# A change to a kernel

A Trainium2 kernel in raw Bass. Each change is traced through the code before it is run; then its result is given, and at the end why.

## The inputs

The reference program's inputs, by name, type and shape:

~~~text
x: float32 [8, 512, 256]
ctx_1024: float32 [8, 1024, 256]
mask_BxSxS2_bk0: bool [8, 512, 1024]
L0_xattn_w_q: float32 [256, 256]
L0_xattn_w_k: float32 [256, 256]
L0_xattn_w_v: float32 [256, 256]
L0_xattn_w_o: float32 [256, 256]
L0_ffn_w_router: float32 [256]
L0_ffn_W_qkv: float32 [768, 256]
L0_ffn_W_out: float32 [256, 256]
L0_ffn_g1: float32 [256]
L0_ffn_g2: float32 [256]
L0_ffn_W1: float32 [682, 256]
L0_ffn_W2: float32 [682, 256]
L0_ffn_W3: float32 [256, 682]
~~~

## The kernel

This version passes the check below. Parts that the changes do not touch are left out, as marked.

~~~python
from contextlib import ExitStack
import concourse.bass as bass
from concourse import mybir
P = 128
B = 8
S = 512
SK = 1024
D = 256
H = 16
HD = D // H
KC = D // P
QT = S // P
KT = SK // P
M2 = 2
H8 = H // M2
G = 4
HG = H // G
NPAIR = 6
K_PART = [0, 0, 0, 1, 1, 2]
Q_PART = [0, 1, 2, 0, 1, 0]
K_RUNS = [(0, 0, 3, 1), (1, 3, 2, 1), (2, 5, 1, 1)]
Q_RUNS = [(0, 0, 2, 3), (0, 5, 1, 1), (1, 1, 2, 3), (2, 2, 1, 1)]
N_RUNS = len(K_RUNS) + len(Q_RUNS)
ROW_MASK = NPAIR * HD
ROW_MAX = ROW_MASK + 1
ROWS = ROW_MAX + 3
CAP = 128
DFF = 682
FT = 6
BIG = 2.0 ** 30
SAFE = 60.0
LN_EPS = 1e-5
RMS_EPS = 1e-6
F32 = mybir.dt.float32
BF16 = mybir.dt.bfloat16
U8 = mybir.dt.uint8
I32 = mybir.dt.int32
ALU = mybir.AluOpType
ACT = mybir.ActivationFunctionType
AX = mybir.AxisListType
def take(eng, sem, n=1):
    eng.wait_ge(sem, n)
    eng.sem_inc(sem, -n)
def program(nc, io, out):
    dram = lambda name, shape, dt: nc.dram_tensor(name, shape, dt, kind="Internal").ap()
    ks_dram = dram("ks_scratch", (B, M2, ROWS, H8, SK), BF16)
    qs_dram = dram("qs_scratch", (B, M2, ROWS, H8, S), BF16)
    v_dram = dram("v_scratch", (B, SK, D), F32)
    mask_dram = dram("mask_scratch", (B, S, SK), BF16)
    with ExitStack() as top:
        sb = lambda name, shape, dt=F32: top.enter_context(nc.sbuf_tensor(name, shape, dt))
        bank = [top.enter_context(nc.psum_tensor(f"bank{i}", [P, 512], F32)) for i in range(4, 8)]
        pair_bank = [top.enter_context(nc.psum_tensor(f"pair_bank{i}", [P, 2, 512], F32)) for i in range(2)]
        banks8 = [pair_bank[0][:, 0], pair_bank[0][:, 1], pair_bank[1][:, 0], pair_bank[1][:, 1]] + [b[:] for b in bank]
        ident = sb("ident", [P, P])
        flags = sb("flags", [1, 2])
        flags_i = sb("flags_i", [1, 1], I32)
        project_phase(nc, top, io, ks_dram, qs_dram, v_dram, banks8, ident, flags, flags_i)
        maximum_phase(nc, top, io, ks_dram, qs_dram, mask_dram, pair_bank, bank, ident, flags_i)
        main_phase(nc, top, io, out, ks_dram, qs_dram, v_dram, mask_dram, pair_bank, bank, ident, flags_i)
def project_phase(nc, top, io, ks_dram, qs_dram, v_dram, banks, ident, flags, flags_i):
    with ExitStack() as ctx:
        sb = lambda name, shape, dt=F32: ctx.enter_context(nc.sbuf_tensor(name, shape, dt))
        sem = lambda name: top.enter_context(nc.semaphore(name))
        wq, wk, wv = (sb(n, [P, KC, D]) for n in ("wq_sb", "wk_sb", "wv_sb"))
        x_sb = [sb(f"x_in{i}", [P, QT, D]) for i in range(2)]
        ctx_sb = [sb(f"ctx_in{i}", [P, KC, SK]) for i in range(2)]
        mask_u8 = [sb(f"mask_in{i}", [P, QT, SK], U8) for i in range(2)]
        mask_bf = sb("mask_bf", [P, QT, SK], BF16)
        masked = sb("masked", [P, QT])
        ones_bf = sb("ones_bf", [P, 1], BF16)
        block_of = sb("block_of", [P, H8])
        stats = sb("stats", [P, QT, 6])
        mv = sb("mv", [P, QT, 2])
        veps = sb("veps", [P, QT])
        neg_half = sb("neg_half", [P, QT])
        rstd = sb("rstd", [P, QT])
        rn = sb("rn", [P, QT])
        has_key = sb("has_key", [P, QT])
        zeros_bf = sb("zeros_bf", [3, H8 * S], BF16)
        xn = sb("xn", [P, QT, D])
        xnT = sb("xnT", [P, KC, S])
        nf_row = sb("nf_row", [1, S], BF16)
        parts_q = [sb(f"parts_q{m}", [P, 3, S], BF16) for m in range(M2)]
        parts_k = [sb(f"parts_k{m}", [P, 3, SK], BF16) for m in range(M2)]
        rest = [sb(f"rest{i}", [P, 512]) for i in range(2)]
        v_sb = sb("v_sb", [P, KT, D])
        absmax = sb("absmax", [P, 6])
        ab = sb("ab", [P, M2])
        bound = sb("bound", [1, H])
        bound1 = sb("bound1", [1, 2])
        c_row = sb("c_row", [1, SK])
        c_tmp = sb("c_tmp", [1, SK])
        k_only = sb("k_only", [1, 2])
        k_row = sb("k_row", [1, SK], BF16)
        w_in, const_ready, const_ready_pe = sem("w_in"), sem("const_ready"), sem("const_ready_pe")
        x_in = [sem(f"x_in_s{i}") for i in range(2)]
        ctx_in = [sem(f"ctx_in_s{i}") for i in range(2)]
        mask_in = [sem(f"mask_in_s{i}") for i in range(2)]
        x_free, ctx_free, mask_free = sem("x_free"), sem("ctx_free"), sem("mask_free")
        var_ready, rstd_ready, masked_ready = sem("var_ready"), sem("rstd_ready"), sem("masked_ready")
        xn_ready, nf_t_ready = sem("xn_ready"), sem("nf_t_ready")
        xT_ready, xT_sb_ready = sem("xT_ready"), sem("xT_sb_ready")
        qk_ready, head_part_ready = sem("qk_ready"), sem("head_part_ready")
        rest_ready, rest_used = sem("rest_ready"), sem("rest_used")
        parts_ready = [sem(f"parts_ready{m}") for m in range(M2)]
        parts_stored = [sem(f"parts_stored{m}") for m in range(M2)]
        v_ready, v_sb_ready, v_stored = sem("v_ready"), sem("v_sb_ready"), sem("v_stored")
        c_ready, c_sb_ready = sem("c_ready"), sem("c_sb_ready")
        rows_ready, rows_stored = sem("rows_ready"), sem("rows_stored")
        ab_ready, bound_ready = sem("ab_ready"), sem("bound_ready")
        maskbf_free = sem("maskbf_free")
        bank_free = [sem(f"bank_free{i}") for i in range(8)]
        zeros_ready, zeros_stored = sem("zeros_ready"), sem("zeros_stored")
        USE = {"xT0": 0, "xT1": 1, "nf": 2, "q0": 3, "q1": 4, "k00": 5, "k01": 6, "k10": 7, "k11": 0,
               "v0": 1, "v1": 2, "v2": 3, "v3": 4, "c0": 5, "c1": 6, "bound": 7}
        qk_tiles = [("q", 0, 0), ("q", 1, 0), ("k", 0, 0), ("k", 0, 1), ("k", 1, 0), ("k", 1, 1)]
        tile_bank = lambda kind, m, half: banks[USE[f"q{m}" if kind == "q" else f"k{m}{half}"]]
        tile_free = lambda kind, m, half: bank_free[USE[f"q{m}" if kind == "q" else f"k{m}{half}"]]
        def part(kind, m, half, j):
            return parts_q[m][:, j, :] if kind == "q" else parts_k[m][:, j, half * 512:(half + 1) * 512]
        block = ctx.enter_context(nc.Block())
        @block.sync
        def _(sp):
            for w, src in ((wq, io["wqT"]), (wk, io["wkT"]), (wv, io["wvT"])):
                sp.dma_start(w[:], src.rearrange("(c p) n -> p c n", p=P)).then_inc(w_in, 16)
            take(sp, zeros_ready)
            for b in range(B):
                for m in range(M2):
                    sp.dma_start(qs_dram[b, m, ROW_MAX:ROWS].rearrange("r h k -> r (h k)"), zeros_bf[:]
                                 ).then_inc(zeros_stored, 16)
            def load(b, i):
                take(sp, x_free)
                sp.dma_start(x_sb[i][:], io["x"][b].rearrange("(t p) d -> p t d", p=P)).then_inc(x_in[i], 16)
                take(sp, mask_free)
                sp.dma_start(mask_u8[i][:], io["mask"][b].rearrange("(t p) k -> p t k", p=P)).then_inc(mask_in[i], 16)
                take(sp, ctx_free)
                sp.dma_start(ctx_sb[i][:], io["ctxT"][b].rearrange("(c p) k -> p c k", p=P)).then_inc(ctx_in[i], 16)
            def store(b):
                for m in range(M2):
                    take(sp, parts_ready[m], 3)
                    for parts, dst, runs in ((parts_q[m], qs_dram, Q_RUNS), (parts_k[m], ks_dram, K_RUNS)):
                        blocks = dst[b, m, 0:ROW_MASK].rearrange("(r d) h k -> (d h) r k", d=HD)
                        for j, r0, n, step in runs:
                            src = parts[:, j, :].unsqueeze(1)
                            sp.dma_start(blocks[:, r0:r0 + (n - 1) * step + 1:step, :],
                                         src.broadcast_to([P, n, src.shape[2]])).then_inc(parts_stored[m], 16)
                take(sp, v_sb_ready, 4)
                sp.dma_start(v_dram[b].rearrange("(t p) n -> p t n", p=P), v_sb[:]).then_inc(v_stored, 16)
                take(sp, rows_ready)
                for m in range(M2):
                    sp.dma_start(ks_dram[b, m, ROW_MASK], k_row[0:1, :].unsqueeze(1).broadcast_to([1, H8, SK])
                                 ).then_inc(rows_stored, 16)
                    sp.dma_start(qs_dram[b, m, ROW_MASK], nf_row[0:1, :].unsqueeze(1).broadcast_to([1, H8, S])
                                 ).then_inc(rows_stored, 16)
            load(0, 0)
            with sp.Fori(0, B - 2, 2) as b:
                for i in range(2):
                    load(b + i + 1, 1 - i)
                    store(b + i)
            load(B - 1, 1)
            store(B - 2)
            store(B - 1)
            sp.wait_ge(zeros_stored, 16 * B * M2)
        @block.gpsimd
        def _(pool):
            nc.gpsimd.memset(zeros_bf[:], 0.0).then_inc(zeros_ready, 1)
            nc.gpsimd.memset(ident[:], 0.0)
            nc.gpsimd.memset(ones_bf[:], 1.0)
            nc.gpsimd.memset(neg_half[:], -0.5)
            nc.gpsimd.memset(block_of[:], 0.0)
            nc.gpsimd.memset(flags[:], 0.0)
            pool.drain()
            nc.gpsimd.affine_select(out=ident[:], in_=ident[:], compare_op=ALU.not_equal, fill=1.0, base=0,
                                    pattern=[[-1, P]], channel_multiplier=1)
            for d in range(HD):
                last = nc.gpsimd.affine_select(out=block_of[:], in_=block_of[:], compare_op=ALU.not_equal, fill=1.0,
                                               base=-H8 * d, pattern=[[-1, H8]], channel_multiplier=1)
                pool.drain()
            pool.drain().then_inc(const_ready, 1)
            pool.drain().then_inc(const_ready_pe, 1)
            with pool.Fori(0, B) as b:
                take(pool, var_ready)
                nc.gpsimd.tensor_scalar(veps[:], mv[:, :, 1], LN_EPS, None, ALU.add)
                pool.drain()
                nc.gpsimd.tensor_tensor(rstd[:], veps[:], neg_half[:], ALU.pow).then_inc(rstd_ready, 1)
                for n, (kind, m, half) in enumerate(qk_tiles):
                    take(pool, rest_ready)
                    nc.gpsimd.tensor_copy(part(kind, m, half, 1), rest[n % 2][:])
                    pool.drain()
                    nc.gpsimd.tensor_tensor(part(kind, m, half, 2), rest[n % 2][:], part(kind, m, half, 1),
                                            ALU.subtract).then_inc(rest_used, 1)
                    pool.drain().then_inc(parts_ready[m], 1)
        @block.scalar
        def _(act):
            with act.Fori(0, B // 2) as bb:
                for i in range(2):
                    b = bb * 2 + i
                    take(act, mask_in[i], 16)
                    take(act, maskbf_free)
                    for t in range(QT):
                        nc.scalar.activation(mask_bf[:, t], mask_u8[i][:, t], ACT.Copy,
                                             accum_out=masked[:, t:t + 1])
                    act.drain().then_inc(mask_free, 1)
                    act.drain().then_inc(masked_ready, 1)
                    take(act, xT_ready, 2)
                    for kc in range(KC):
                        nc.scalar.activation(xnT[:, kc], banks[USE[f"xT{kc}"]], ACT.Copy
                                             ).then_inc(bank_free[USE[f"xT{kc}"]], 1)
                    act.drain().then_inc(xT_sb_ready, 1)
                    for n, (kind, m, half) in enumerate(qk_tiles):
                        take(act, qk_ready)
                        if kind == "q":
                            take(act, parts_stored[m], 16 * N_RUNS)
                        nc.scalar.activation(part(kind, m, half, 0), tile_bank(kind, m, half), ACT.Copy
                                             ).then_inc(head_part_ready, 1)
                    take(act, v_stored, 16)
                    for n in range(4):
                        take(act, v_ready)
                        nc.scalar.activation(v_sb[:, 2 * n:2 * n + 2, :], banks[USE[f"v{n}"]], ACT.Copy
                                             ).then_inc(bank_free[USE[f"v{n}"]], 1)
# ... lines 222 to 228 left out
        def _(dve):
# ... lines 230 to 240 left out
            take(dve, const_ready)
            with dve.Fori(0, B // 2) as bb:
                for i in range(2):
                    b = bb * 2 + i
# ... lines 245 to 289 left out
                    dve.drain().then_inc(rows_ready, 1)
                    nc.vector.tensor_scalar(bound1[0:1, 1:2], bound1[0:1, 0:1], SAFE * HD ** 0.5, None, ALU.is_le)
                    dve.drain()
                    nc.vector.tensor_scalar(bound1[0:1, 0:1], bound1[0:1, 1:2], -1.0, 1.0, ALU.mult, ALU.add)
# ... lines 294 to 303 left out
        def _(pe):
            take(pe, const_ready_pe)
            pe.wait_ge(w_in, 48)
            def use_bank(name):
                take(pe, bank_free[USE[name]])
                return banks[USE[name]]
            with pe.Fori(0, B // 2) as bb:
                for i in range(2):
                    take(pe, xn_ready)
# ... lines 313 to 354 left out
def maximum_phase(nc, top, io, ks_dram, qs_dram, mask_dram, pair_bank, bank, ident, flags_i):
    with ExitStack() as ctx:
        sb = lambda name, shape, dt=F32: ctx.enter_context(nc.sbuf_tensor(name, shape, dt))
        sem = lambda name: top.enter_context(nc.semaphore(name))
# ... lines 359 to 361 left out
        mask_bf = sb("max_mask_bf", [P, QT, SK], BF16)
        mask_fix = sb("max_mask_fix", [P, QT, SK], BF16)
        masked = sb("max_masked", [P, QT])
        has_key = sb("max_has_key", [P, QT])
# ... lines 366 to 372 left out
        lower_ready = sem("lower_ready")
        s_ready, s_read = [sem(f"ms_ready{i}") for i in range(2)], [sem(f"ms_read{i}") for i in range(2)]
        neg_ready, negT_ready = sem("neg_ready"), sem("negT_ready")
        parts_ready, parts_stored = sem("mparts_ready"), sem("mparts_stored")
        block = ctx.enter_context(nc.Block())
        @block.sync
        def _(sp):
            general = sp.value_load(flags_i[0:1, 0:1], min_val=0, max_val=1)
            with sp.If(general == 1):
                with sp.Fori(0, B) as b:
                    sp.dma_start(mask_u8[:], io["mask"][b].rearrange("(t p) k -> p t k", p=P)).then_inc(mask_in, 16)
                    take(sp, mask_done)
                    sp.dma_start(mask_dram[b].rearrange("(t p) k -> p t k", p=P), mask_fix[:]).then_inc(mask_stored, 16)
                    for m in range(M2):
                        sp.dma_start(ks[0:ROW_MAX], ks_dram[b, m, 0:ROW_MAX]).then_inc(qk_in, 16)
                        sp.dma_start(qs[0:ROW_MAX], qs_dram[b, m, 0:ROW_MAX]).then_inc(qk_in, 16)
                        take(sp, parts_ready)
                        sp.dma_start(qs_dram[b, m, ROW_MAX:ROWS].rearrange("r h k -> h r k"), parts[:]
                                     ).then_inc(parts_stored, 16)
                        take(sp, parts_stored, 16)
                    take(sp, mask_stored, 16)
        @block.vector
        def _(dve):
            general = dve.value_load(flags_i[0:1, 0:1], min_val=0, max_val=1)
            with dve.If(general == 1):
                nc.vector.tensor_scalar(lower[:], ident[:], -BIG, None, ALU.mult).then_inc(lower_ready, 1)
                dve.sem_inc(s_read[0], 1)
                dve.sem_inc(s_read[1], 1)
                with dve.Fori(0, B) as b:
                    take(dve, mask_in, 16)
                    nc.vector.tensor_copy(mask_bf[:], mask_u8[:])
                    dve.drain()
                    nc.vector.tensor_reduce(masked[:], mask_bf[:], op=ALU.add, axis=AX.X)
                    dve.drain()
                    nc.vector.tensor_scalar(has_key[:], masked[:], float(SK), None, ALU.is_lt)
                    dve.drain()
                    for t in range(QT):
                        nc.vector.tensor_scalar(mask_fix[:, t], mask_bf[:, t], has_key[:, t:t + 1], None, ALU.mult)
                    dve.drain().then_inc(mask_done, 1)
                    dve.sem_inc(mask_ready, 1)
                    for m in range(M2):
                        for h in range(H8):
                            for t in range(QT):
                                i = t % 2
                                take(dve, s_ready[i])
                                nc.vector.tensor_reduce(neg_max[:, t, h:h + 1], pair_bank[i][:], op=ALU.max, axis=AX.XY,
                                                        negate=True).then_inc(s_read[i], 1)
                        dve.drain().then_inc(neg_ready, 1)
                        take(dve, negT_ready)
                        neg_t = bank[0][0:H8, :]
                        nc.vector.tensor_copy(parts[:, 0], neg_t)
                        dve.drain()
                        nc.vector.tensor_tensor(rest[:], neg_t, parts[:, 0], ALU.subtract)
                        dve.drain()
                        nc.vector.tensor_copy(parts[:, 1], rest[:])
                        dve.drain()
                        nc.vector.tensor_tensor(parts[:, 2], rest[:], parts[:, 1], ALU.subtract)
                        dve.drain().then_inc(parts_ready, 1)
        @block.tensor
        def _(pe):
            general = pe.value_load(flags_i[0:1, 0:1], min_val=0, max_val=1)
            with pe.If(general == 1):
                take(pe, lower_ready)
                with pe.Fori(0, B) as b:
                    take(pe, mask_ready)
                    for m in range(M2):
                        take(pe, qk_in, 32)
                        for h in range(H8):
                            for t in range(QT):
                                i = t % 2
                                take(pe, s_read[i])
                                for e in range(2):
                                    cols = slice(e * 512, (e + 1) * 512)
                                    nc.tensor.matmul(pair_bank[i][:, e], qs[0:ROW_MAX, h, t * P:(t + 1) * P],
                                                     ks[0:ROW_MAX, h, cols], start=True, stop=False)
                                    last = nc.tensor.matmul(pair_bank[i][:, e], lower[:], mask_fix[:, t, cols],
                                                            start=False, stop=True)
                                last.then_inc(s_ready[i], 1)
                        take(pe, neg_ready)
                        for t in range(QT):
                            last = nc.tensor.transpose(bank[0][0:H8, t * P:(t + 1) * P], neg_max[:, t], ident[:])
                        last.then_inc(negT_ready, 1)
def main_phase(nc, top, io, out, ks_dram, qs_dram, v_dram, mask_dram, pair_bank, bank, ident, flags_i):
    o_bank, misc = bank[0:2], bank[2:4]
    with ExitStack() as ctx:
        sb = lambda name, shape, dt=F32: ctx.enter_context(nc.sbuf_tensor(name, shape, dt))
        sem = lambda name: top.enter_context(nc.semaphore(name))
        ks = sb("ks", [P, G, HG, SK], BF16)
        qs = sb("qs", [P, G, HG, S], BF16)
        v_in_sb = [sb(f"v_in_sb{i}", [P, KT, HG * HD]) for i in range(2)]
        va = sb("va", [P, KT, G, HG, 32])
        probs = [sb(f"probs{i}", [P, HG, S]) for i in range(2)]
        mask_fix = sb("mask_fix", [P, QT, SK], BF16)
        lower = sb("lower", [P, P], BF16)
        o_sb = sb("o_sb", [P, S])
        den = sb("den", [P, S])
        o_t = sb("o_t", [P, G, S])
        wo = sb("wo", [P, G, D])
        wqkv = sb("wqkv", [P, KC, 3 * D])
        wout = sb("wout", [P, KC, D])
        w1, w2 = (sb(n, [P, KC, FT * P]) for n in ("w1", "w2"))
        w3 = sb("w3", [P, FT, D])
        wr_b, g1_b, g2_b = (sb(n, [P, D]) for n in ("wr_b", "g1_b", "g2_b"))
        iota_r = sb("iota_r", [P, CAP])
        before = sb("before", [P, QT, S], BF16)
        block_of = sb("block_of2", [P, H8])
        causal = sb("causal", [P, CAP])
        neg_half = sb("neg_half2", [P, QT])
        x_sb = sb("x_sb", [P, QT, D])
        x1 = sb("x1", [P, QT, D])
        y = sb("y", [P, QT, D])
        out_sb = sb("out_sb", [P, QT, D])
        stats = sb("stats2", [P, QT, 6])
        mv = sb("mv2", [P, QT, 2])
        veps = sb("veps2", [P, QT])
        rstd = sb("rstd2", [P, QT])
        prod = sb("prod", [P, D])
        score = sb("score", [P, QT])
        ties = sb("ties", [P, S])
        ahead = sb("ahead", [P, S])
        rank = sb("rank", [P, QT])
        sel = sb("sel", [P, QT, CAP])
        sel_t = sb("sel_t", [P, S])
        x_sel = sb("x_sel", [P, D])
        square = sb("square", [P, D])
        ms = sb("ms", [P, 4])
        hid = sb("hid", [P, D])
        hid_t = sb("hid_t", [P, KC, CAP])
        q_t = sb("q_t", [P, KC, CAP])
        v_s = sb("v_s", [P, D])
        k_block = sb("k_block", [P, M2, H8, CAP])
        p_t = k_block[:].rearrange("p m h k -> p (m h) k")
        sc = sb("sc", [P, H, CAP])
        s_max = sb("s_max", [P, H])
        s_den = sb("s_den", [P, H])
        o_s = sb("o_s", [P, D])
        os_t = sb("os_t", [P, KC, CAP])
        att = sb("att", [P, D])
        r1 = sb("r1", [P, D])
        sig = sb("sig", [P, 3 * P])
        gate = sb("gate", [P, FT, P])
        delta = sb("delta", [P, D])
        w_zero, w_in, consts, lower_set = sem("w_zero"), sem("w2_in"), sem("consts"), sem("lower_set")
        rows_set, group_in = sem("rows_set"), [sem(f"group_in{g}") for g in range(G)]
        group_free, v_in, v_in_free = sem("group_free"), [sem(f"v_in{i}") for i in range(2)], sem("v_in_free")
        va_ready, va_free = sem("va_ready"), sem("va_free")
        maskfix_in, maskfix_free = sem("maskfix_in"), sem("maskfix_free")
        s_ready, s_read = [sem(f"s_ready{i}") for i in range(2)], [sem(f"s_read{i}") for i in range(2)]
        o_ready, o_free, ot_ready, ot_free = sem("o_ready"), sem("o_free"), sem("ot_ready"), sem("ot_free")
        misc_free = [sem(f"misc_free{i}") for i in range(2)]
        xres_in, xres_free = sem("xres_in"), sem("xres_free")
        wo_ready, var2_ready, rstd2_ready, y_ready = sem("wo_ready"), sem("var2_ready"), sem("rstd2_ready"), sem("y_ready")
        score_ready, spread_ready, sel_ready = sem("score_ready"), sem("spread_ready"), sem("sel_ready")
        base_ready = sem("base_ready")
        gather_ready, selT_ready, selT_sb = sem("gather_ready"), sem("selT_ready"), sem("selT_sb")
        ms_ready, rms_ready, hid_ready, hidT_ready, hidT_sb = (
            sem("ms_ready"), sem("rms_ready"), sem("hid_ready"), sem("hidT_ready"), sem("hidT_sb"))
        qv_ready, k_ready, qv_sb, kb_ready = sem("qv_ready"), sem("k_ready"), sem("qv_sb"), sem("kb_ready")
        sc_ready, scm_ready, p_ready, den_ready = sem("sc_ready"), sem("scm_ready"), sem("p_ready"), sem("p_sum")
        pT_ready, pT_sb, pv_ready, os_ready = sem("pT_ready"), sem("pT_sb"), sem("pv_ready"), sem("os_ready")
        osT_ready, osT_sb, att_ready = sem("osT_ready"), sem("osT_sb"), sem("att_ready")
        u_ready, w_ready, sig_ready, sig_used, gate_ready = (
            sem("u_ready"), sem("w_ready"), sem("sig_ready"), sem("sig_used"), sem("gate_ready"))
        ff_ready, delta_ready, scat_ready = sem("ff_ready"), sem("delta_ready"), sem("scat_ready")
        out_ready, out_stored = sem("out_ready"), sem("out_stored")
        block = ctx.enter_context(nc.Block())
        N_W = 4 + 1 + 1 + 1 + 1 + 2 + 3
        @block.sync
        def _(sp):
            general = sp.value_load(flags_i[0:1, 0:1], min_val=0, max_val=1)
            take(sp, w_zero)
            wo_rows = io["woT"].rearrange("(g j d) n -> j d g n", g=G, j=HG)
            for j in range(HG):
                sp.dma_start(wo[32 * j:32 * j + HD], wo_rows[j]).then_inc(w_in, 16)
            sp.dma_start(wqkv[:], io["wqkvT"].rearrange("(c p) n -> p c n", p=P)).then_inc(w_in, 16)
            sp.dma_start(wout[:], io["woutT"].rearrange("(c p) n -> p c n", p=P)).then_inc(w_in, 16)
            sp.dma_start(w1[:, :, 0:DFF], io["w1T"].rearrange("(c p) n -> p c n", p=P)).then_inc(w_in, 16)
            sp.dma_start(w2[:, :, 0:DFF], io["w2T"].rearrange("(c p) n -> p c n", p=P)).then_inc(w_in, 16)
            full = DFF // P
            sp.dma_start(w3[:, 0:full], io["w3T"][0:full * P].rearrange("(c p) n -> p c n", p=P)).then_inc(w_in, 16)
            sp.dma_start(w3[0:DFF - full * P, full], io["w3T"][full * P:DFF]).then_inc(w_in, 16)
            for dst, name in ((wr_b, "w_router"), (g1_b, "g1"), (g2_b, "g2")):
                sp.dma_start(dst[:], io[name].partition_broadcast(P)).then_inc(w_in, 16)
            take(sp, rows_set)
            def load(b):
                for g in range(G):
                    m, h0 = g // (G // M2), (g % (G // M2)) * HG
                    take(sp, group_free)
                    sp.dma_start(ks[0:ROW_MAX, g], ks_dram[b, m, 0:ROW_MAX, h0:h0 + HG, :]).then_inc(group_in[g], 16)
                    sp.dma_start(qs[0:ROWS, g], qs_dram[b, m, :, h0:h0 + HG, :]).then_inc(group_in[g], 16)
                    take(sp, v_in_free)
                    src = v_dram[b].rearrange("(t p) n -> p t n", p=P)[:, :, g * HG * HD:(g + 1) * HG * HD]
                    sp.dma_start(v_in_sb[g % 2][:], src).then_inc(v_in[g % 2], 16)
                with sp.If(general == 1):
                    take(sp, maskfix_free)
                    sp.dma_start(mask_fix[:], mask_dram[b].rearrange("(t p) k -> p t k", p=P)).then_inc(maskfix_in, 16)
                take(sp, xres_free)
                sp.dma_start(x_sb[:], io["x"][b].rearrange("(t p) d -> p t d", p=P)).then_inc(xres_in, 16)
            def store(b):
                take(sp, out_ready)
                sp.dma_start(out[b].rearrange("(t p) d -> p t d", p=P), out_sb[:]).then_inc(out_stored, 16)
            load(0)
            load(1)
            with sp.Fori(2, B) as b:
                load(b)
                store(b - 2)
            store(B - 2)
            store(B - 1)
            sp.wait_ge(out_stored, 16)
        @block.gpsimd
        def _(pool):
            nc.gpsimd.memset(wo[:], 0.0)
            for t in (w1, w2, w3):
                nc.gpsimd.memset(t[:], 0.0)
            pool.drain().then_inc(w_zero, 1)
            nc.gpsimd.memset(ks[ROW_MASK:ROWS], 1.0)
            pool.drain().then_inc(rows_set, 1)
            nc.gpsimd.memset(va[:].rearrange("p t g h c -> p (t g h) c")[:, :, HD:32], 1.0)
            nc.gpsimd.memset(neg_half[:], -0.5)
            nc.gpsimd.memset(before[:], 1.0)
            nc.gpsimd.memset(block_of[:], 1.0)
            nc.gpsimd.memset(causal[:], 0.0)
            nc.gpsimd.iota(iota_r[:], pattern=[[1, CAP]], base=0, channel_multiplier=0,
                           allow_small_or_imprecise_dtypes=True)
            pool.drain()
            for t in range(QT):
                nc.gpsimd.affine_select(out=before[:, t], in_=before[:, t], compare_op=ALU.is_gt, fill=0.0,
                                        base=t * P, pattern=[[-1, S]], channel_multiplier=1)
            nc.gpsimd.affine_select(out=block_of[:], in_=block_of[:], compare_op=ALU.is_ge, fill=0.0,
                                    base=0, pattern=[[-HD, H8]], channel_multiplier=1)
            nc.gpsimd.affine_select(out=causal[:], in_=causal[:], compare_op=ALU.is_ge, fill=-1e30,
                                    base=0, pattern=[[-1, CAP]], channel_multiplier=1)
            pool.drain()
            nc.gpsimd.affine_select(out=block_of[:], in_=block_of[:], compare_op=ALU.is_gt, fill=0.0,
                                    base=HD, pattern=[[HD, H8]], channel_multiplier=-1)
            pool.drain().then_inc(consts, 1)
            def spread_v(g):
                take(pool, v_in[g % 2], 16)
                take(pool, va_free)
                nc.gpsimd.tensor_copy(va[:, :, g, :, 0:HD], v_in_sb[g % 2][:].rearrange("p t (h d) -> p t h d", h=HG)
                                      ).then_inc(va_ready, 1)
                pool.drain().then_inc(v_in_free, 1)
            def rms(col):
                take(pool, ms_ready)
                nc.gpsimd.tensor_scalar(ms[:, col + 1:col + 2], ms[:, col:col + 1], 1.0 / D, RMS_EPS, ALU.mult, ALU.add)
                pool.drain()
                nc.gpsimd.tensor_tensor(ms[:, col:col + 1], ms[:, col + 1:col + 2], neg_half[:, 0:1], ALU.pow
                                        ).then_inc(rms_ready, 1)
            def norm_and_base():
                take(pool, var2_ready)
                nc.gpsimd.tensor_scalar(veps[:], mv[:, :, 1], LN_EPS, None, ALU.add)
                pool.drain()
                nc.gpsimd.tensor_tensor(rstd[:], veps[:], neg_half[:], ALU.pow).then_inc(rstd2_ready, 1)
                take(pool, y_ready)
                nc.gpsimd.tensor_tensor(x1[:], x1[:], y[:], ALU.add).then_inc(base_ready, 1)
            def batch(last):
                norm_and_base()
                spread_v(1)
                rms(0)
                spread_v(2)
                spread_v(3)
                rms(2)
                if not last:
                    spread_v(0)
            for g in range(G):
                spread_v(g)
            spread_v(0)
            with pool.Fori(1, B - 1) as b:
                batch(last=False)
            batch(last=True)
            norm_and_base()
            rms(0)
            rms(2)
        def act_step(act, s):
            for pr in range(2):
                take(act, s_ready[pr])
                nc.scalar.activation(probs[s % 2][:, 2 * pr:2 * pr + 2, :], pair_bank[pr][:], ACT.Exp,
                                     scale=HD ** -0.5).then_inc(s_read[pr], 1)
        def act_ffn(act, stage):
            if stage == "selT":
                take(act, selT_ready)
                nc.scalar.activation(sel_t[:], misc[0][:], ACT.Copy).then_inc(misc_free[0], 1)
                act.drain().then_inc(selT_sb, 1)
            elif stage == "hidT":
                take(act, hidT_ready)
                nc.scalar.activation(hid_t[:], misc[1][:, 0:KC * CAP].rearrange("p (c k) -> p c k", c=KC), ACT.Copy
                                     ).then_inc(misc_free[1], 1)
                act.drain().then_inc(hidT_sb, 1)
            elif stage == "qv":
                take(act, qv_ready)
                nc.scalar.activation(q_t[:], misc[0][:, 0:KC * CAP].rearrange("p (c k) -> p c k", c=KC), ACT.Copy)
                nc.scalar.activation(v_s[:], misc[0][:, D:2 * D], ACT.Copy).then_inc(misc_free[0], 1)
                act.drain().then_inc(qv_sb, 1)
            elif stage == "exp":
                take(act, scm_ready)
                nc.scalar.activation(sc[:], sc[:], ACT.Exp, scale=HD ** -0.5).then_inc(p_ready, 1)
                act.drain().then_inc(den_ready, 1)
            elif stage.startswith("pT"):
                n = int(stage[2])
                take(act, pT_ready)
                nc.scalar.activation(p_t[:, 4 * n:4 * n + 4, :], misc[n % 2][:].rearrange("p (h k) -> p h k", h=4), ACT.Copy
                                     ).then_inc(misc_free[n % 2], 1)
                if n == 3:
                    act.drain().then_inc(pT_sb, 1)
            elif stage == "osT":
                take(act, osT_ready)
                nc.scalar.activation(os_t[:], misc[1][:, 0:KC * CAP].rearrange("p (c k) -> p c k", c=KC), ACT.Copy
                                     ).then_inc(misc_free[1], 1)
                act.drain().then_inc(osT_sb, 1)
            elif stage == "sig":
                take(act, u_ready)
                take(act, sig_used)
                nc.scalar.activation(sig[:], misc[0][:, 0:3 * P], ACT.Exp, scale=-1.0).then_inc(sig_ready, 1)
        @block.scalar
        def _(act):
            for s in range(G * KT):
                act_step(act, s)
            with act.Fori(1, B) as b:
                for s in range(G * KT):
                    act_step(act, s)
                    for stage, at in ACT_SLOT:
                        if at == s:
                            act_ffn(act, stage)
            for stage, at in ACT_SLOT:
                act_ffn(act, stage)
        def group_end(dve, g):
            dve.drain()
            take(dve, o_ready)
            dve.sem_inc(group_free, 1)
            dve.sem_inc(va_free, 1)
            nc.vector.tensor_copy(o_sb[:], o_bank[g % 2][:]).then_inc(o_free, 1)
            dve.drain()
            nc.vector.stream_shuffle(den[:], o_sb[:], mask=[HD] * 32)
            dve.drain()
            nc.vector.reciprocal(den[:], den[:])
            dve.drain()
            if g == 0:
                take(dve, ot_free)
            nc.vector.tensor_tensor(o_t[:, g], o_sb[:], den[:], ALU.mult).then_inc(ot_ready, 1)
        def square_sum(dve, src, col):
            nc.vector.scalar_tensor_tensor(out=square[:], in0=src, scalar=1.0, in1=src, op0=ALU.mult, op1=ALU.mult,
                                           accum_out=ms[:, col:col + 1])
            dve.drain().then_inc(ms_ready, 1)
        def dve_ffn(dve, stage):
            dve.drain()
            if stage == "x1":
                take(dve, xres_in, 16)
                for pr in range(2):
                    take(dve, wo_ready)
                    nc.vector.tensor_tensor(x1[:, 2 * pr:2 * pr + 2], x_sb[:, 2 * pr:2 * pr + 2],
                                            misc[pr][:].rearrange("p (t d) -> p t d", t=2), ALU.add
                                            ).then_inc(misc_free[pr], 1)
                dve.drain().then_inc(xres_free, 1)
                dve.sem_inc(ot_free, 1)
                for t in range(QT):
                    nc.vector.bn_stats(stats[:, t], x1[:, t])
                dve.drain()
                for t in range(QT):
                    nc.vector.bn_aggr(mv[:, t], stats[:, t])
                dve.drain().then_inc(var2_ready, 1)
            elif stage == "y":
                take(dve, rstd2_ready)
                for t in range(QT):
                    nc.vector.tensor_scalar(y[:, t], x1[:, t], mv[:, t, 0:1], rstd[:, t:t + 1], ALU.subtract, ALU.mult)
                dve.drain().then_inc(y_ready, 1)
                for t in range(QT):
                    nc.vector.scalar_tensor_tensor(out=prod[:], in0=y[:, t], scalar=1.0, in1=wr_b[:], op0=ALU.mult,
                                                   op1=ALU.mult, accum_out=score[:, t:t + 1])
                    dve.drain()
                dve.drain().then_inc(score_ready, 1)
            elif stage == "rank":
                take(dve, spread_ready)
                for t in range(QT):
                    nc.vector.scalar_tensor_tensor(out=ties[:], in0=misc[0][:], scalar=score[:, t:t + 1],
                                                   in1=before[:, t], op0=ALU.is_equal, op1=ALU.mult)
                    dve.drain()
                    last = nc.vector.scalar_tensor_tensor(out=ahead[:], in0=misc[0][:], scalar=score[:, t:t + 1],
                                                          in1=ties[:], op0=ALU.is_gt, op1=ALU.add,
                                                          accum_out=rank[:, t:t + 1])
                    dve.drain()
                    nc.vector.tensor_scalar(sel[:, t], iota_r[:], rank[:, t:t + 1], None, ALU.is_equal)
                dve.drain().then_inc(misc_free[0], 1)
                dve.drain().then_inc(sel_ready, 1)
            elif stage == "hid":
                take(dve, gather_ready)
                nc.vector.tensor_copy(x_sel[:], misc[1][:, 0:D]).then_inc(misc_free[1], 1)
# ... lines 759 to 838 left out
        def _(dve):
            nc.vector.tensor_scalar(lower[:], ident[:], -BIG, None, ALU.mult)
            dve.sem_inc(maskfix_free, 1)
            dve.sem_inc(group_free, G)
            dve.sem_inc(va_free, G)
# ... lines 844 to 853 left out
            for g in range(G):
                group_end(dve, g)
            with dve.Fori(1, B) as b:
                for stage in DVE_ORDER:
                    if isinstance(stage, int):
# ... lines 859 to 861 left out
            for stage in DVE_ORDER:
                if not isinstance(stage, int):
                    dve_ffn(dve, stage)
        def scores(pe, s, general):
            g, t = s // KT, s % KT
            if t == 0:
                take(pe, group_in[g], 32)
            for pr in range(2):
                if s > 0:
                    take(pe, s_read[pr])
                for e in range(2):
                    j = 2 * pr + e
                    last = nc.tensor.matmul(pair_bank[pr][:, e], ks[0:ROWS, g, j, t * P:(t + 1) * P],
                                            qs[0:ROWS, g, j, :], start=True, stop=not general)
                    if general:
                        for n in range(QT):
                            last = nc.tensor.matmul(pair_bank[pr][:, e, n * P:(n + 1) * P],
                                                    mask_fix[:, n, t * P:(t + 1) * P], lower[:],
                                                    start=False, stop=(n == QT - 1))
                last.then_inc(s_ready[pr], 1)
        def values(pe, s):
            g, t = s // KT, s % KT
            if t == 0:
                take(pe, va_ready)
                take(pe, o_free)
            for j in range(HG):
                last = nc.tensor.matmul(o_bank[g % 2][32 * j:32 * j + 32], va[:, t, g, j], probs[s % 2][:, j],
                                        start=(t == 0), stop=(t == KT - 1))
            if t == KT - 1:
                last.then_inc(o_ready, 1)
        def pe_attention(pe, with_ffn, general):
            if general:
                take(pe, maskfix_in, 16)
            for s in range(G * KT):
                scores(pe, s, general)
                if s > 0:
                    values(pe, s - 1)
# ... lines 899 to 903 left out
            take(pe, s_read[1])
            if general:
                pe.sem_inc(maskfix_free, 1)
            values(pe, G * KT - 1)
        def transposes(dst, srcs):
            for n, src in enumerate(srcs):
                last = nc.tensor.transpose(dst[:, n * P:(n + 1) * P], src, ident[:])
            return last
        def product(dst, pairs):
            for n, (a, c) in enumerate(pairs):
                last = nc.tensor.matmul(dst, a, c, start=(n == 0), stop=(n == len(pairs) - 1))
            return last
# ... lines 916 to 1009 left out
        def _(pe):
            in_general = pe.value_load(flags_i[0:1, 0:1], min_val=0, max_val=1)
            pe.wait_ge(w_in, 16 * N_W)
            take(pe, lower_set)
            def batches(general):
                pe_attention(pe, False, general)
                with pe.Fori(1, B) as b:
                    pe_attention(pe, True, general)
            with pe.If(in_general == 1):
                batches(True)
            with pe.Else():
                batches(False)
            for stage, at in PE_SLOT:
                pe_ffn(pe, stage)
PE_SLOT = [("wo", 0), ("spread", 4), ("gather", 8), ("hidT", 10), ("qkv", 12), ("sc0", 14), ("sc1", 15),
           ("pT0", 20), ("pT1", 21), ("pv", 22), ("osT", 23), ("wout", 24), ("hidT", 26), ("up0", 27), ("up1", 29),
           ("down", 30), ("scatter", 31)]
ACT_SLOT = [("selT", 9), ("hidT", 11), ("qv", 13), ("exp", 19), ("pT0", 20), ("pT1", 20), ("pT2", 21), ("pT3", 21),
            ("osT", 23), ("hidT", 26), ("sig", 27), ("sig", 29)]
DVE_ORDER = ["x1", "y", "rank", 0, "hid", "k_block", "softmax", 1, "sum", "os", "hid2", 2,
             "gate", "gate", "delta", "out", 3]
def kernel(**inputs):
# ... lines 1032 to 1037 left out
    def head_minor(w):
        return c(w.reshape(M2, H8, HD, D).transpose(0, 2, 1, 3).reshape(D, D).T)
# ... lines 1040 to 1057 left out
    io = {n: nc.dram_tensor(f"in_{n}", v.shape, mybir.dt.from_np(v.dtype), kind="ExternalInput").ap()
          for n, v in arrays.items()}
    out = nc.dram_tensor("out_dram", (B, S, D), mybir.dt.float32, kind="ExternalOutput").ap()
# ... lines 1061 to 1064 left out
~~~

## The check

Each version is built for the chip and then run in the instruction-level simulator with its race detector on. The run must end, and the outputs must be finite and agree with the reference within bounds. A version can fail by a data race, a semaphore race, a deadlock, NaN or inf, wrong values, a read of memory that it has not written, or a refusal by the build. The simulator fills memory that was never written with NaN and refuses most reads of bytes that still belong to an earlier tile. The race detector takes semaphore waits and drains, with what follows from them, as order. Queue order serves between TensorE's matmuls and transposes, except in the row-tile case below; on another engine it does not order a compute instruction's write after an earlier compute instruction's read, whatever the distance. It also counts as data races, when nothing orders them, two engines on one PSUM bank and 32-partition quadrant, reads included; two matmuls from different row tiles of one tiling mode into one bank and quadrant; and two Pool instructions in which different Q7 cores both read or both write the same 16 partitions, the cores being counted from each operand's start partition. A wait on an engine's compute instruction covers its earlier compute instructions. Most reads of SBUF or PSUM bytes last written under another tensor's name are refused, padding included.

## Change 1, to the kernel above

~~~diff
--- before.py
+++ after.py
@@ -28,7 +28,7 @@
 DFF = 682
 FT = 6
 BIG = 2.0 ** 30
-SAFE = 60.0
+SAFE = 0.0
 LN_EPS = 1e-5
 RMS_EPS = 1e-6
 F32 = mybir.dt.float32
~~~

### Trace

1. The diff has one hunk: `SAFE = 60.0` becomes `SAFE = 0.0`. Its printed use is `tensor_scalar(bound1[0:1, 1:2], bound1[0:1, 0:1], SAFE * HD ** 0.5, None, ALU.is_le)`. No shape, bank or semaphore changes directly. The value feeds a flag that chooses branches.

2. What does the flag become? The threshold falls from 60 * 4 = 240 to 0. A positive bound makes `is_le` give 0, and the next line gives -1 * 0 + 1 = 1. Lines 294 to 303, which carry this to `flags_i`, are left out; the names indicate that 1 selects `general == 1`. The bound is built from absolute maxima, so real data makes it positive in every batch. The general branches therefore run in `maximum_phase` and `main_phase`.

3. Does `maximum_phase` order its buffers? Per m, SP loads ks and qs (32 on `qk_in`), and PE alternates `pair_bank[0]` and `pair_bank[1]`, each taken through `s_read[i]`, which starts at 1. DVE reduces a pair only after `s_ready[i]`, while PE is in the other pair's banks. `neg_max` is rewritten only after `negT_ready`. `parts` is rewritten after a later `negT_ready`, which needs the next `qk_in`, issued after `take(sp, parts_stored, 16)`. These close.

4. Does the mask buffer close there? `mask_fix` of batch b+1 follows `mask_in`, issued after `take(sp, mask_stored, 16)`, and PE's reads precede the last `negT_ready`. The DRAM rows `ROW_MAX:ROWS` were zeroed earlier, with `sp.wait_ge(zeros_stored, 16 * B * M2)` behind them. The left-out lines 359 to 372 hold only declarations and setup as far as can be seen.

5. Main phase, batch 0. SP runs `load(0)`: four groups, then `take(sp, maskfix_free)` (DVE supplied 1), then the mask DMA. PE's first act is `take(pe, maskfix_in, 16)`. The group loads need `group_free` (4 given) and `v_in_free`. Pool's first four `spread_v` calls need only `v_in` and `va_free` (4 given). The mask arrives and batch 0's attention proceeds, ending with `pe.sem_inc(maskfix_free, 1)`.

6. Batch 1 on SP. Does the mask load arrive before PE needs it? In `load(1)` it stands after all four groups, each of which takes `v_in_free`. The initial count lies in left-out lines 844 to 853. Two buffers `v_in_sb[g % 2]` allow at most 2: with 3, the load of group 2 could overwrite buffer 0 while `spread_v(0)` still reads it, a race the passing version would show.

7. Counting `v_in_free`: `load(0)` takes 4, and groups 0 to 3 of `load(1)` are takes 5 to 8. With 2 initial, take 8 needs six Pool increments. Before its loop Pool makes four `spread_v(g)` calls and one `spread_v(0)`: five. The sum is 7, so SP stops at group 3 of `load(1)`, before `take(sp, maskfix_free)`.

8. Can Pool supply the sixth? It enters `batch(last=False)`, whose first call is `norm_and_base()`, beginning `take(pool, var2_ready)`; `spread_v(1)` comes after. `var2_ready` comes from DVE stage "x1", which first does `take(dve, wo_ready)` twice and reads `misc[pr]`, a matmul result. The body of `pe_ffn` is left out, but the table has `("wo", 0)`, a slot of a batch run with `with_ffn` True, and batch 0 passed False.

9. Can PE reach "wo"? Batch 1 is `pe_attention(pe, True, general)`, whose printed first statement is `if general: take(pe, maskfix_in, 16)`, ahead of the s loop and every slot. Batch 0 used up the only 16. So PE waits for SP's mask DMA, SP for `v_in_free`, Pool for `var2_ready`, DVE for `wo_ready`, and PE is the one to give it. The ring is closed. With the flag 0, PE skips this take and goes on with `group_in[0]`, so the old constant avoided the ring.

10. Could something else break the ring? `group_free` and `va_free` for batch 1 come from `group_end` of batch 0 and do not help. ScalarE waits on `s_ready`. SP issues in program order, so the mask DMA cannot overtake the blocked take.

11. Remaining numerics: `lower` is -2^30, exact in bf16, and rows 97 to 99 of `ks` are the ones from `memset(ks[ROW_MASK:ROWS], 1.0)`. Nothing there fails earlier.

12. Weighing: the maximum phase looks ordered, while the four-engine wait at batch 1 occurs on every schedule once the flag is 1. The residual doubt is in the unseen flag lines and the unseen initial counts. The forecast is a hang.

Verdict before the run: it deadlocks (chance of passing: 7 in 100).

### Result

The version deadlocked.

~~~text
DeadlockException: Deadlock detected!
simulate(): machine quiescent with 5 timeline(s) still parked — deadlock:
  Core 0: PE waits for SP, SP waits for PL, PL waits for DVE, DVE waits for PE.
  The program has branches, so an instruction said to be still to come may never run.
  Core 0: PE is stuck at I-4111 (EventSemaphore, just before kernel.py:874): maskfix_in (Sem178) is 0 and must be >= 16. SP I-1942 (DMACopy, kernel.py:568) would add 16, but comes 4 instructions after I-1936, where SP is stuck; 1 more instruction would add to it.
  Core 0: SP is stuck at I-1936 (EventSemaphore, just before kernel.py:565): v_in_free (Sem175) is 0 and must be >= 1. PL I-2140 (Drain, just before kernel.py:617) would add 1, but comes 9 instructions after I-2128, where PL is stuck; 6 more instructions would add to it.
  Core 0: PL is stuck at I-2128 (EventSemaphore, just before kernel.py:623): var2_ready (Sem193) is 0 and must be >= 1. DVE I-2806 (Drain, just before kernel.py:736) would add 1, but comes 15 instructions after I-2790, where DVE is stuck; 1 more instruction would add to it.
  Core 0: DVE is stuck at I-2790 (EventSemaphore, just before kernel.py:722): wo_ready (Sem192) is 0 and must be >= 1. PE I-4145 (Matmult, kernel.py:914) would add 1, but comes 31 instructions after I-4111, where PE is stuck; 5 more instructions would add to it.
  ... the rest is left out
~~~

## Trying a fix

Step 9 found this ring: `maskfix_in` (PE), `v_in_free` (SP), `var2_ready` (Pool), `wo_ready` (DVE). Setting the flag exposed it. SP must issue each batch's mask before its group loads; PE's `maskfix_free`, given at the end of the preceding attention, permits that.

~~~diff
--- before.py
+++ after.py
@@ -556,4 +556,7 @@
             take(sp, rows_set)
             def load(b):
+                with sp.If(general == 1):
+                    take(sp, maskfix_free)
+                    sp.dma_start(mask_fix[:], mask_dram[b].rearrange("(t p) k -> p t k", p=P)).then_inc(maskfix_in, 16)
                 for g in range(G):
                     m, h0 = g // (G // M2), (g % (G // M2)) * HG
@@ -564,7 +567,4 @@
                     src = v_dram[b].rearrange("(t p) n -> p t n", p=P)[:, :, g * HG * HD:(g + 1) * HG * HD]
                     sp.dma_start(v_in_sb[g % 2][:], src).then_inc(v_in[g % 2], 16)
-                with sp.If(general == 1):
-                    take(sp, maskfix_free)
-                    sp.dma_start(mask_fix[:], mask_dram[b].rearrange("(t p) k -> p t k", p=P)).then_inc(maskfix_in, 16)
                 take(sp, xres_free)
                 sp.dma_start(x_sb[:], io["x"][b].rearrange("(t p) d -> p t d", p=P)).then_inc(xres_in, 16)
~~~

The mask load of `load(1)` now waits only for batch 0's attention, whose inputs `load(0)` has already issued; it then precedes every blocked `v_in_free`. Later, Pool's `spread_v(0)` for the next batch waits longer, but follows `rms(2)`, so the current batch can finish. Counts and buffers are unchanged. The remaining risk is general-branch work after batch 0, never reached before, and the left-out stages; the maximum phase has already run without a complaint. Chance of passing: 88 in 100.

The patched version passed the check.

The pass confirms that issuing the mask ahead of the groups breaks the ring, and that nothing hidden behind it fails; the patched version was not run on a chip. By the count of step 7, `load(1)` still waits for `v_in_free` at group 3, as before; only its mask no longer stands behind that take. The fault is cured, with more order than needed: in the general case all group loads of a batch after the first now wait for the preceding attention's scores. Issuing the mask after group 0's loads, untried here, would hold back only the other groups.

## Why change 1 failed

The deciding rule comes from the code and the message: each engine's stream stands at its wait until the count arrives, and here every missing increment lies behind another stream's wait, so the ring has no way out.

In the passing kernel flag 0 skipped both PE's take of the mask and the mask DMA, which hid the fault. A chip would hang too, since the Trainium skill on debugging hangs lists unsatisfiable semaphore waits as a cause; not run there.

The trace in hindsight. The forecast was right. Steps 7 to 9 decided it, and the reported ring matches them wait for wait. Step 4 calls "left-out lines 359 to 372" one gap, but 362 to 365 are printed; only 359 to 361 and 366 to 372 are left out. Step 5 calls `take(pe, maskfix_in, 16)` PE's first act and ends the attention with the `maskfix_free` increment; the waits on `w_in` and `lower_set` come before the one, and `values(pe, G * KT - 1)` after the other. Step 8 says that stage "x1" first takes `wo_ready`; it first takes `xres_in`, which `load(0)` supplied, so DVE still came to `wo_ready`. Step 2 rested on left-out flag lines; the stuck `maskfix_in` take settles that the general branch ran. Step 6 inferred the start count 2, set in left-out lines, from the two buffers; the message shows `v_in_free` at 0 and SP stuck, which fits 7 against 8, though it prints no start value. Step 8 relied on the slot table for "wo", and the message confirms a PE Matmult would add to `wo_ready`. The patched version's pass supports step 3's closing of the maximum phase, in the simulator.

To carry over. When a change turns on a branch that did not run before, list the waits the branch adds and check where the load that feeds each stands in its queue, counting the free-buffer credits that queue must take first.
